# A change to a kernel

A Trainium2 kernel in raw Bass. Each change is traced through the code before it is run; then its result is given, and at the end why.

## The inputs

From the reference program:

~~~python
kernel_name = 'mk_xattn_ffn_d2_seqx_r8_19fb0f'
~~~

The reference program's inputs, by name, type and shape:

~~~text
x: float32 [16, 128, 256]
ctx_2048: float32 [16, 128, 256]
L0_ffn_base_w: float32 [256, 256]
L0_ffn_base_b: float32 [256]
L0_ffn_router_w: float32 [8, 256]
L0_ffn_router_b: float32 [8]
L0_ffn_lora_A: float32 [8, 256, 16]
L0_ffn_lora_B: float32 [8, 16, 256]
L1_xattn_gamma: float32 []
L1_ffn_w1: float32 [1024, 256]
L1_ffn_w2: float32 [256, 1024]
L1_ffn_gamma: float32 [256]
~~~

## The kernel

This version passes the check below. Parts that the changes do not touch are left out, as marked.

~~~python
from contextlib import ExitStack
import concourse.bass as bass
from concourse import mybir
F32 = mybir.dt.float32
BF16 = mybir.dt.bfloat16
U32 = mybir.dt.uint32
I32 = mybir.dt.int32
ALU = mybir.AluOpType
ACT = mybir.ActivationFunctionType
AX = mybir.AxisListType
NB = 16
P = 128
D = 256
DH = 16
H0 = D // DH
H1 = P // DH
FT = D // P
NE = 8
ER = 128
NFF = D + ER + NE
HID = 1024
HT = HID // P
PARTS = 3
RUN = PARTS * DH
STK = 6 * DH
STM = STK + 2
G = 4
LN_EPS = 1e-5
RMS_EPS = 1e-6
QEPS = 1e-5
SCALE = DH ** -0.5
MASKED = -1e30
ROUND = 12582912.0
LORA_SCALE = 2.0
Q_SINGLE = (0, 0, 1)
K_SINGLE = (0, 1, 0)
LOAD, PREP, SCORE0, MID, SCORE1, LATE = 3, 2, 1, 0, -1, -2
FIRST, LAST = -PREP, NB - 1 - LATE
W_ITERATIONS = (0, 1)
LOOP = (1 - LATE, NB - LOAD)
X_GROUPS = ((0, 1), (1, 2), (2, 4), (4, NB))
S_ORDER = [SCORE0] * (H0 // G) + [SCORE1] * H1
ST_ORDER = [MID] * (H0 // G) + [LATE] * H1
T_MAX1, T_MAX0, T_XH1, T_Q0, T_GATED, T_BACK = range(6)
T_ORDER = [LATE, SCORE0, MID, PREP, MID, LATE]
UT_ORDER = [MID, LATE]
def active(t, offset):
    return not isinstance(t, int) or 0 <= t + offset < NB
def ordinal(order, n, t):
    start = t if isinstance(t, int) else LOOP[0]
    before = sum(active(u, o) for u in range(FIRST, start) for o in order)
    here = sum(active(t, o) for o in order[:n])
    return before + here if isinstance(t, int) else (t - LOOP[0]) * len(order) + before + here
class Steps:
    def __init__(self, engine, sem, b, per):
        self.engine, self.sem, self.at = engine, sem, b * per
    def done(self, instruction):
        instruction.then_inc(self.sem, 1)
        self.at = self.at + 1
        return self
    def wait(self):
        self.engine.wait_ge(self.sem, self.at)
def head_column(h):
    return (h % H1) * FT + h // H1
def column_head(c):
    return (c % FT) * H1 + c // FT
def program(nc, x, kv, w_ff, base_b, router_b, lora_b, attn_gamma, w1, w2, mlp_gamma, out):
    with ExitStack() as ctx:
        def sb(name, shape, dt=F32):
            return ctx.enter_context(nc.sbuf_tensor(name, shape, dt))
        def bank(name, shape, dt=F32):
            return ctx.enter_context(nc.psum_tensor(name, shape, dt))
        def sem(name):
            return ctx.enter_context(nc.semaphore(name))
        k_parts = nc.dram_tensor("k_parts", [NB, 2, P, PARTS * D], BF16, kind="Internal").ap()
        q0_parts = nc.dram_tensor("q0_parts", [NB, P, PARTS * D], BF16, kind="Internal").ap()
        q1_parts = nc.dram_tensor("q1_parts", [NB, P, PARTS * D], BF16, kind="Internal").ap()
# ... lines 78 to 85 left out
        wff_sb = sb("wff_sb", [P, FT, NFF])
        lora_b_sb = sb("lora_b_sb", [ER, D])
        base_b_all = sb("base_b_all", [P, D])
        router_b_all = sb("router_b_all", [P, NE])
# ... lines 90 to 147 left out
        xh1_t = sb("xh1_t", [P, FT, P])
        logits = sb("logits", [P, NE])
# ... lines 150 to 185 left out
        ps_ff = bank("ps_ff", [P, 512])
        ps_ut = bank("ps_ut", [P, 512])
# ... lines 188 to 190 left out
        consts_ready = sem("consts_ready")
# ... lines 192 to 233 left out
        ut_read = sem("ut_read")
        xh1_turned = sem("xh1_turned")
        ff_ready = sem("ff_ready")
        router_step = sem("router_step")
# ... lines 238 to 257 left out
        STREAM_DONE = sum(active(u, o) for u in range(FIRST, LAST + 1) for o in T_ORDER)
        block = ctx.enter_context(nc.Block())
        def stream(b):
            return xs[:, b * D:(b + 1) * D] if isinstance(b, int) else xs[:, bass.ts(b, D)]
        def iterations(engine, body):
            for t in range(FIRST, LOOP[0]):
                body(t, t % 2)
            with engine.Fori(0, (LOOP[1] - LOOP[0]) // 2) as turn:
                body(turn * 2 + LOOP[0], LOOP[0] % 2)
                body(turn * 2 + (LOOP[0] + 1), (LOOP[0] + 1) % 2)
            for t in range(LOOP[1], LAST + 1):
                body(t, t % 2)
        def plain(engine):
            engine.sem_inc(waited, 1)
        def run_rows(parts):
            return bass.AP(parts.tensor, parts.offset, [[D, RUN], [DH * PARTS * D, H1], [1, D]])
        def single_rows(parts, part):
            return bass.AP(parts.tensor, parts.offset + part * D,
                           [[PARTS * D, DH], [DH * PARTS * D, H1], [1, D]])
        def load_stack(sp, stack, odd, parts, singles, landed):
            view = stack[:, odd, :].rearrange("r (h l) -> r h l", h=H1)
            sp.dma_start(view[0:RUN], run_rows(parts)).then_inc(landed, 16)
            for n, part in enumerate(singles):
                r = RUN + n * DH
                sp.dma_start(view[r:r + DH], single_rows(parts, part)).then_inc(landed, 16)
        @block.sync
        def _(sp):
            def load_kv(b):
                sp.wait_ge(k_split_step, b * 4)
                sp.wait_ge(v0_placed, b)
                sp.dma_start(kv_in[:, :, :], kv[b]).then_inc(kv_landed, 16)
            def load_v1(b):
                sp.wait_ge(v1_placed, b)
                sp.dma_start(v1_in[:, :], kv[b, :, 0, :]).then_inc(v1_landed, 16)
            def store_k(b):
                sp.wait_ge(k_split_step, b * 4 + 4)
                sp.dma_start(k_parts[b].rearrange("l p c -> p l c"),
                             k_split[:, :, :, :].rearrange("p l t c -> p l (t c)")).then_inc(k_parts_out, 16)
            def store_q0(t):
                b = t + PREP
                sp.wait_ge(t_read, ordinal(T_ORDER, T_Q0, t) + 1)
                sp.dma_start(q0_parts[b], q0_t[:, :, :].rearrange("p t c -> p (t c)")).then_inc(q0_parts_out, 16)
            def store_q1(b):
                sp.wait_ge(ln2_step, b * 8 + 8)
                sp.dma_start(q1_parts[b], q1_split[:, :, :].rearrange("p t c -> p (t c)")).then_inc(q1_parts_out, 16)
            def load_stacks0(b, odd):
                if not (isinstance(b, int) and b < 2):
                    sp.wait_ge(pv0_done, b - 1)
                sp.wait_ge(k_parts_out, b * 16 + 16)
                load_stack(sp, k0, odd, k_parts[b, 0], [PARTS - 1 - n for n in K_SINGLE], k0_landed)
                sp.wait_ge(q0_parts_out, b * 16 + 16)
                load_stack(sp, q0, odd, q0_parts[b], Q_SINGLE, q0_landed)
            def load_k1(b, odd):
                if not (isinstance(b, int) and b < 2):
                    sp.wait_ge(pv1_done, b - 1)
                load_stack(sp, k1, odd, k_parts[b, 1], [PARTS - 1 - n for n in K_SINGLE], k1_landed)
            def load_q1(b, odd):
                sp.wait_ge(q1_parts_out, b * 16 + 16)
                load_stack(sp, q1, odd, q1_parts[b], Q_SINGLE, q1_landed)
            def max0_rows(t, odd):
                sp.wait_ge(t_read, ordinal(T_ORDER, T_MAX0, t) + 1)
                for n in range(2):
                    sp.dma_start(q0[STK + n:STK + n + 1, odd, :].rearrange("r (c q) -> r c q", c=H0),
                                 max0_t[n * H0:(n + 1) * H0, :]).then_inc(max0_landed, 16)
            def max1_rows(t, odd):
                sp.wait_ge(t_read, ordinal(T_ORDER, T_MAX1, t) + 1)
                for n in range(2):
                    sp.dma_start(q1[STK + n:STK + n + 1, odd, :].rearrange("r (h q) -> r h q", h=H1),
                                 max1_t[n * H1:(n + 1) * H1, :, :].rearrange("h f q -> h (f q)")).then_inc(max1_landed, 16)
# ... lines 327 to 330 left out
            for dst, src in ((wff_sb[:, :, :], w_ff.rearrange("(k p) n -> p k n", p=P)),
                             (lora_b_sb[:, :], lora_b),
                             (base_b_all[:, :], base_b.partition_broadcast(P)),
                             (router_b_all[:, :], router_b.partition_broadcast(P)),
                             (attn_gamma_all[:, :], attn_gamma.partition_broadcast(P)),
                             (mlp_gamma_all[:, :], mlp_gamma.partition_broadcast(P))):
                sp.dma_start(dst, src).then_inc(weights_in, 16)
            def body(t, odd):
                if active(t, LATE):
                    max1_rows(t, (odd + LATE) % 2)
                if active(t, SCORE1):
                    store_q1(t + SCORE1)
                    load_k1(t + SCORE1, (odd + SCORE1) % 2)
                    load_q1(t + SCORE1, (odd + SCORE1) % 2)
                if active(t, SCORE0):
                    max0_rows(t, (odd + SCORE0) % 2)
                if active(t, SCORE1):
                    load_v1(t + SCORE1)
                if active(t, PREP):
                    store_k(t + PREP)
                if active(t, LOAD):
                    load_kv(t + LOAD)
                if active(t, PREP):
                    store_q0(t)
                    load_stacks0(t + PREP, (odd + PREP) % 2)
                if isinstance(t, int) and t == FIRST:
                    sp.dma_start(w1_sb[:, :].rearrange("p (k n) -> p k n", k=FT),
                                 w1.rearrange("(k p) n -> p k n", p=P)).then_inc(mlp_weights_in, 16)
# ... lines 359 to 366 left out
        def _(pool):
            for tile, value in ((ident, 0.0), (ident_bf, 0.0), (mask_q, 0.0), (mask_k, 0.0)):
                pool.memset(tile[:], value).then_inc(masks_zeroed, 1)
            pool.iota(iota8_i[:, :], pattern=[[1, NE]], base=0, channel_multiplier=0).then_inc(masks_zeroed, 1)
            pool.wait_ge(masks_zeroed, 5)
            step = Steps(pool, consts_ready, 0, 11)
# ... lines 373 to 389 left out
            def split_k_high(b):
                pool.wait_ge(kv_landed, b * 16 + 16)
                pool.wait_ge(k_parts_out, b * 16)
                step = Steps(pool, k_split_step, b, 4)
                plain(pool)
                step.done(pool.tensor_scalar(k_split[:, :, 2, :], kv_in[:, :, :], 1.0, None, ALU.mult)).wait()
                step.done(pool.tensor_tensor(k_rest[:, :, :], kv_in[:, :, :], k_split[:, :, 2, :], ALU.subtract))
            def split_k_mid(b):
                step = Steps(pool, k_split_step, b, 4)
                step.at = step.at + 2
                step.wait()
                plain(pool)
                step.done(pool.tensor_scalar(k_split[:, :, 1, :], k_rest[:, :, :], 1.0, None, ALU.mult))
            def split_k_low(b):
                step = Steps(pool, k_split_step, b, 4)
                step.at = step.at + 3
                step.wait()
                step.done(pool.tensor_tensor(k_split[:, :, 0, :], k_rest[:, :, :], k_split[:, :, 1, :], ALU.subtract))
            def place_v0(b, odd):
                pool.wait_ge(kv_landed, b * 16 + 16)
                if not (isinstance(b, int) and b < 2):
                    pool.wait_ge(pv0_done, b - 1)
                plain(pool)
                pool.tensor_scalar(v0[:, odd, :, 0:DH], kv_in[:, 1, :].rearrange("p (h d) -> p h d", d=DH), 1.0, None,
                                   ALU.mult).then_inc(v0_placed, 1)
            def place_v1(b):
                pool.wait_ge(v1_landed, b * 16 + 16)
                pool.wait_ge(pv1_done, b)
                plain(pool)
                pool.tensor_scalar(v1[:, :, 0:DH], v1_in[:, :].rearrange("p (h d) -> p h d", d=DH), 1.0, None,
                                   ALU.mult).then_inc(v1_placed, 1)
            def rstd(b, per, ln_step, after, mv, var, out_, sem_, steps):
                pool.wait_ge(ln_step, b * per + after)
                step = Steps(pool, sem_, b, steps)
                plain(pool)
                step.done(pool.tensor_scalar(var[:, :], mv[:, 1:2], LN_EPS, None, ALU.add)).wait()
                step.done(pool.tensor_tensor(out_[:, :], var[:, :], neg_half[:, :], ALU.pow))
                return step
            def mid(b):
                step = rstd(b, 5, ln1_step, 4, mv1, var1, rstd1, rstd1_step, 3)
                if isinstance(b, int) and b == 0:
                    pool.wait_ge(weights_in, 6 * 16)
                pool.wait_ge(ln2_step, b * 8)
                step.done(pool.tensor_tensor(x1b[:, :], x1[:, :], base_b_all[:, :], ALU.add))
            def body(t, odd):
                if active(t, PREP):
                    split_k_high(t + PREP)
                    rstd(t + PREP, 7, ln0_step, 2, mv0, var0, rstd0, rstd0_step, 2)
                    split_k_mid(t + PREP)
                if active(t, MID):
                    mid(t + MID)
                if active(t, PREP):
                    split_k_low(t + PREP)
                    place_v0(t + PREP, (odd + PREP) % 2)
                if active(t, MID):
                    rstd(t + MID, 8, ln2_step, 3, mv2, var2, rstd2, rstd2_step, 2)
                if active(t, SCORE1):
                    place_v1(t + SCORE1)
            iterations(pool, body)
            with pool.Fori(0, NB) as b:
# ... lines 450 to 452 left out
                step.done(pool.tensor_scalar(rms_in[:, :], mv3[:, 1:2], 1.0 + RMS_EPS, LN_EPS * RMS_EPS, ALU.mult,
                                             ALU.add)).wait()
                step.done(pool.tensor_tensor(rms[:, :], rms_in[:, :], neg_half[:, :], ALU.pow))
        @block.tensor
        def _(pe):
            pe.wait_ge(consts_ready, 11)
            def take_t(use, t):
                n = ordinal(T_ORDER, use, t)
                if not (isinstance(n, int) and n == 0):
                    pe.wait_ge(t_read, n)
            def take_ut(use, t):
                n = ordinal(UT_ORDER, use, t)
                if not (isinstance(n, int) and n == 0):
                    pe.wait_ge(ut_read, n)
            def take_s(use, t, order, freed):
                n = ordinal(order, use, t)
                if not (isinstance(n, int) and n < 2):
                    pe.wait_ge(freed, n - 1)
            def scores1(t, odd, h):
                b = t + SCORE1
                odd = (odd + SCORE1) % 2
                if h == 0:
                    pe.wait_ge(k1_landed, b * 64 + 64)
                    pe.wait_ge(q1_landed, b * 64 + 64)
                take_s(H0 // G + h, t, S_ORDER, s_reduced)
                for f in range(FT):
                    last = pe.matmul(ps_s[h % 2][:, f * D:(f + 1) * D], q1[0:STK, odd, h * D + f * P:h * D + (f + 1) * P],
                                     k1[0:STK, odd, h * D:(h + 1) * D], start=(f == 0), stop=True, skip_group_check=True)
                last.then_inc(s_ready, 1)
            def scores1_t(t, odd, h):
                b = t + LATE
                odd = (odd + LATE) % 2
                if h == 0:
                    pe.wait_ge(max1_landed, b * 32 + 32)
                take_s(H0 // G + h, t, ST_ORDER, st_exped)
                for f in range(FT):
                    last = pe.matmul(ps_st[h % 2][:, f * D:(f + 1) * D], k1[0:STM, odd, h * D + f * P:h * D + (f + 1) * P],
                                     q1[0:STM, odd, h * D:(h + 1) * D], start=(f == 0), stop=True, skip_group_check=True)
                last.then_inc(st_ready, 1)
            def scores0(t, odd, g):
                b = t + SCORE0
                odd = (odd + SCORE0) % 2
                if g == 0:
                    pe.wait_ge(k0_landed, b * 64 + 64)
                    pe.wait_ge(q0_landed, b * 64 + 64)
                take_s(g, t, S_ORDER, s_reduced)
                out_ = ps_s[g % 2]
                pe.matmul(out_[:, :], ident_bf[:, :], mask_q[:, :, :].rearrange("p g k -> p (g k)"), start=True,
                          stop=False, skip_group_check=True)
                for j in range(G):
                    c = (g * G + j) * P
                    last = pe.matmul(out_[:, j * P:(j + 1) * P], q0[0:STK, odd, c:c + P], k0[0:STK, odd, c:c + P], start=False,
                                     stop=(j == G - 1), skip_group_check=True)
                last.then_inc(s_ready, 1)
            def scores0_t(t, odd, g):
                b = t + MID
                if g == 0:
                    pe.wait_ge(max0_landed, b * 32 + 32)
                take_s(g, t, ST_ORDER, st_exped)
                out_ = ps_st[g % 2]
                pe.matmul(out_[:, :], ident_bf[:, :], mask_k[:, :, :].rearrange("p g k -> p (g k)"), start=True,
                          stop=False, skip_group_check=True)
                for j in range(G):
                    c = (g * G + j) * P
                    last = pe.matmul(out_[:, j * P:(j + 1) * P], k0[0:STM, odd, c:c + P], q0[0:STM, odd, c:c + P], start=False,
                                     stop=(j == G - 1), skip_group_check=True)
                last.then_inc(st_ready, 1)
            def pv0(t, odd, g):
                b = t + MID
                if g == 0:
                    pe.wait_ge(v0_placed, b + 1)
                    pe.wait_ge(u0_copied, b)
                    if not (isinstance(t, int) and t + LATE - 1 < 0):
                        pe.wait_ge(u1_copied, t + LATE)
                pe.wait_ge(st_exped, ordinal(ST_ORDER, g, t) + 1)
                for j in range(G):
                    h = column_head(g * G + j)
                    last = pe.matmul(ps_u[32 * j:32 * j + 32, g * P:(g + 1) * P],
                                     v0[:, odd, h, :],
                                     p0[:, g, j * P:(j + 1) * P], start=True, stop=True, skip_group_check=True)
                if g == H0 // G - 1:
                    last.then_inc(pv0_done, 1)
            def pv1(t, g):
                b = t + LATE
                if g == 0:
                    pe.wait_ge(v1_placed, b + 1)
                    pe.wait_ge(u0_copied, NB if isinstance(t, int) and t >= NB else t + MID + 1)
                    pe.wait_ge(u1_copied, b)
                pe.wait_ge(st_exped, ordinal(ST_ORDER, H0 // G + g * G + G - 1, t) + 1)
                for f in range(FT):
                    for j in range(G):
                        h = g * G + j
                        last = pe.matmul(ps_u[32 * j:32 * j + 32, g * D:(g + 1) * D],
                                         v1[:, f * H1 + h, :],
                                         p1[:, h, f * D:(f + 1) * D], start=(f == 0), stop=(f == FT - 1),
                                         skip_group_check=True)
                if g == H1 // G - 1:
                    last.then_inc(pv1_done, 1)
            def turn_u0(t):
                b = t + MID
                pe.wait_ge(u0_copied, b + 1)
                take_ut(0, t)
                for g in range(H0 // G):
                    last = pe.transpose(ps_ut[:, g * P:(g + 1) * P], u0[:, g, :], ident[:, :])
                last.then_inc(ut0_turned, 1)
            def turn_u1(t):
                b = t + LATE
                pe.wait_ge(u1_copied, b + 1)
                take_ut(1, t)
                for f in range(FT):
                    for g in range(H1 // G):
                        n = f * (H1 // G) + g
                        last = pe.transpose(ps_ut[:, n * P:(n + 1) * P], u1[:, g, f * P:(f + 1) * P], ident[:, :])
                last.then_inc(ut1_turned, 1)
            def turn_max1(t):
                b = t + LATE
                pe.wait_ge(max1_step, b * 2 + 2)
                take_t(T_MAX1, t)
                for f in range(FT):
                    last = pe.transpose(ps_t_h[0:2 * H1, f, :], max1_split[:, f, :, :].rearrange("p s h -> p (s h)"),
                                        ident_bf[:, :])
                last.then_inc(max1_turned, 1)
            def turn_max0(t):
                b = t + SCORE0
                pe.wait_ge(max0_step, b * 2 + 2)
                take_t(T_MAX0, t)
                pe.transpose(ps_t_h[0:2 * H0, 0, :], max0_split[:, :, :].rearrange("p s h -> p (s h)"),
                             ident_bf[:, :]).then_inc(max0_turned, 1)
            def moe(t):
                b = t + MID
                pe.wait_ge(ln1_step, b * 5 + 5)
                take_t(T_XH1, t)
                for f in range(FT):
                    last = pe.transpose(ps_t[:, f * P:(f + 1) * P], xh1[:, f * P:(f + 1) * P], ident[:, :])
                last.then_inc(xh1_turned, 1)
                pe.wait_ge(t_read, ordinal(T_ORDER, T_XH1, t) + 1)
                pe.wait_ge(ln2_step, b * 8)
                if isinstance(b, int) and b == 0:
                    pe.wait_ge(weights_in, 6 * 16)
                    pe.wait_ge(w_step, 3)
                for f in range(FT):
                    last = pe.matmul(ps_ff[:, 0:NFF], xh1_t[:, f, :], wff_sb[:, f, :], start=(f == 0), stop=False,
                                     skip_group_check=True)
                last.then_inc(ff_ready, 1)
            def lora(t):
                b = t + MID
                pe.wait_ge(router_step, b * 12 + 12)
                take_t(T_GATED, t)
                pe.transpose(ps_t[:, 0:P], gated[:, :], ident[:, :]).then_inc(gated_turned, 1)
                pe.wait_ge(t_read, ordinal(T_ORDER, T_GATED, t) + 1)
                pe.matmul(ps_ff[:, 0:D], gated_t[:, :], lora_b_sb[:, :], start=False, stop=True,
                          skip_group_check=True).then_inc(lora_done, 1)
            def turn_q0(t):
                b = t + PREP
                pe.wait_ge(ln0_step, b * 7 + 7)
                take_t(T_Q0, t)
                for part in range(PARTS):
                    for f in range(FT):
                        last = pe.transpose(ps_t_h[:, part * FT + f, :], q0_split[:, part, f * P:(f + 1) * P],
                                            ident_bf[:, :])
                last.then_inc(q0_turned, 1)
            def turn_back(t):
                b = t + LATE
                pe.wait_ge(ut_read, ordinal(UT_ORDER, 1, t) + 1)
                take_t(T_BACK, t)
                for f in range(FT):
                    last = pe.transpose(ps_t[:, f * P:(f + 1) * P], a1[:, f, :], ident[:, :])
                last.then_inc(back_turned, 1)
            def body(t, odd):
                late, mid_, first, second = active(t, LATE), active(t, MID), active(t, SCORE0), active(t, SCORE1)
                if mid_:
                    scores0_t(t, odd, 0)
                    scores0_t(t, odd, 1)
                if late:
                    turn_max1(t)
                if first:
                    scores0(t, odd, 0)
                if mid_:
                    scores0_t(t, odd, 2)
                if first:
                    scores0(t, odd, 1)
                if mid_:
                    scores0_t(t, odd, 3)
                    pv0(t, odd, 0)
                if first:
                    scores0(t, odd, 2)
                if mid_:
                    for g in range(1, H0 // G):
                        pv0(t, odd, g)
                    turn_u0(t)
                if first:
                    scores0(t, odd, 3)
                for h in range(G):
                    if late:
                        scores1_t(t, odd, h)
                if first:
                    turn_max0(t)
                if mid_:
                    moe(t)
                for h in range(G):
                    if late:
                        scores1_t(t, odd, G + h)
                    if h == 0 and active(t, PREP):
                        turn_q0(t)
                    if second and h < G - 1:
                        scores1(t, odd, h)
                if late:
                    pv1(t, 0)
                if second:
                    scores1(t, odd, G - 1)
                if mid_:
                    lora(t)
                if second:
                    scores1(t, odd, G)
                if late:
                    pv1(t, 1)
                if second:
                    scores1(t, odd, G + 1)
                if late:
                    turn_u1(t)
                if second:
                    scores1(t, odd, G + 2)
                if late:
                    turn_back(t)
                if second:
                    scores1(t, odd, G + 3)
                if isinstance(t, int) and t == FIRST + 1:
                    pe.wait_ge(w_step, 2)
                    pe.matmul(ps_ff[:, 0:2], ones[:, :], w_sum[:, :], start=True, stop=True).then_inc(w_total, 1)
            iterations(pe, body)
            def turn_input(b):
                pe.wait_ge(in_step, b * 10 + 9)
                for f in range(FT):
                    last = pe.transpose(ps_t_h[:, f, :], xq[:, f * P:(f + 1) * P], ident_bf[:, :])
                last.then_inc(xq_turned, 1)
            def up(b):
                pe.wait_ge(in_step, b * 10 + 10)
                pe.wait_ge(gelu_done, b * 2)
                for n in range(2):
                    for f in range(FT):
                        last = pe.matmul(ps_st[n][:, :], xq_t[:, f, :], w1_q[:, f, n * 512:(n + 1) * 512],
                                         start=(f == 0), stop=(f == FT - 1))
                    last.then_inc(hid_ready, 1)
            def turn_hidden(b):
                pe.wait_ge(out_step, b * 8 + 6)
                for k in range(HT):
                    last = pe.transpose(ps_ut_bf[:, k, :], hq[:, k * P:(k + 1) * P], ident_bf[:, :])
                last.then_inc(hq_turned, 1)
            def down(b):
                pe.wait_ge(out_step, b * 8 + 7)
                for k in range(HT):
                    last = pe.matmul(ps_ff[:, 0:D], hq_t[:, k, :], w2_q[:, k, :], start=(k == 0), stop=(k == HT - 1))
                last.then_inc(y_ready, 1)
            def mlp(b):
                turn_hidden(b)
                turn_input(b + 1)
                down(b)
                up(b + 1)
# ... lines 711 to 719 left out
        def _(act):
            def exp0(t, g):
                b = t + MID
                if g == 0:
                    act.wait_ge(pv0_done, b)
                act.wait_ge(st_ready, ordinal(ST_ORDER, g, t) + 1)
                act.activation(p0[:, g, :], ps_st[g % 2][:, :], ACT.Exp, scale=SCALE).then_inc(st_exped, 1)
            def exp1(t, h):
                b = t + LATE
                if h == 0:
                    act.wait_ge(pv1_done, b)
                act.wait_ge(st_ready, ordinal(ST_ORDER, H0 // G + h, t) + 1)
                act.activation(p1[:, h, :], ps_st[h % 2][:, :], ACT.Exp, scale=SCALE).then_inc(st_exped, 1)
            def round_weight(n, w):
                act.wait_ge(w_step, 5)
                act.activation(w[:, :], w[:, :], ACT.Identity, scale=w_scale[:, n:n + 1],
                               bias=round_all[:, :]).then_inc(w_rounded, 1)
            def body(t, odd):
                late, mid_ = active(t, LATE), active(t, MID)
                b, bl = t + MID, t + LATE
                if mid_:
                    exp0(t, 0)
                    exp0(t, 1)
                if late:
                    act.wait_ge(max1_turned, bl + 1)
                    act.wait_ge(max1_landed, bl * 32)
                    act.copy(max1_t[:, :, :], ps_t_h[0:2 * H1, 0:FT, :]).then_inc(t_read, 1)
                if mid_:
                    exp0(t, 2)
                    exp0(t, 3)
                    act.wait_ge(pv0_done, b + 1)
                    act.wait_ge(ut0_turned, b)
                    act.copy(u0[:, :, :].rearrange("p g q -> p (g q)"), ps_u[:, :]).then_inc(u0_copied, 1)
                if late:
                    for h in range(G):
                        exp1(t, h)
                if active(t, SCORE0):
                    act.wait_ge(max0_turned, t + SCORE0 + 1)
                    act.wait_ge(max0_landed, (t + SCORE0) * 32)
                    act.copy(max0_t[:, :], ps_t_h[0:2 * H0, 0, :]).then_inc(t_read, 1)
                if mid_:
                    act.wait_ge(xh1_turned, b + 1)
                    act.copy(xh1_t[:, :, :].rearrange("p f q -> p (f q)"), ps_t[:, 0:D]).then_inc(t_read, 1)
                if late:
                    exp1(t, G)
                if mid_:
                    act.wait_ge(router_step, b * 12 + 3)
                    act.activation(e2[:, :], gap[:, :], ACT.Exp).then_inc(e2_ready, 1)
                if active(t, PREP):
                    act.wait_ge(q0_turned, t + PREP + 1)
                    act.wait_ge(q0_parts_out, (t + PREP) * 16)
                    act.copy(q0_t[:, :, :].rearrange("p t c -> p (t c)"), ps_t_bf[:, 0:PARTS * D]).then_inc(t_read, 1)
                if late:
                    for h in range(G + 1, H1):
                        exp1(t, h)
                if mid_:
                    act.wait_ge(gated_turned, b + 1)
                    act.copy(gated_t[:, :], ps_t[:, 0:P]).then_inc(t_read, 1)
                if late:
                    act.wait_ge(pv1_done, bl + 1)
                    act.wait_ge(ut1_turned, bl)
                    act.copy(u1[:, :, :].rearrange("p g q -> p (g q)"), ps_u[:, :]).then_inc(u1_copied, 1)
                if isinstance(t, int) and t in W_ITERATIONS:
                    n = W_ITERATIONS.index(t)
                    round_weight(n, (w1_sb, w2_sb)[n])
            iterations(act, body)
            def round_input(b):
                act.wait_ge(in_step, b * 10 + 8)
                act.activation(xr[:, :], xn[:, :], ACT.Identity, scale=qscale[:, 0:1], bias=round_all[:, :]).then_inc(xr_ready, 1)
            def gelu(b):
                for n in range(2):
                    act.wait_ge(hid_ready, b * 2 + n + 1)
                    act.activation(hid[:, n * 512:(n + 1) * 512], ps_st[n][:, :], ACT.Gelu,
                                   scale=dequant[:, 0:1]).then_inc(gelu_done, 1)
            def round_hidden(b):
                act.wait_ge(out_step, b * 8 + 4)
                act.activation(hr[:, :], hid[:, :], ACT.Identity, scale=qscale[:, 1:2], bias=round_all[:, :]).then_inc(hr_ready, 1)
            def mlp(b):
                round_hidden(b)
                round_input(b + 1)
                gelu(b + 1)
# ... lines 801 to 807 left out
        def _(dve):
            def row_stats(step, src, stats, mv):
                plain(dve)
                step.done(dve.bn_stats(stats[:, :], src)).wait()
                plain(dve)
                step.done(dve.bn_aggr(mv[:, :], stats[:, :]))
            def split_q(step, xh, rest, split):
                step.done(dve.tensor_copy(split[:, 0, :], xh[:, :])).wait()
                step.done(dve.tensor_tensor(rest[:, :], xh[:, :], split[:, 0, :], ALU.subtract)).wait()
                step.done(dve.tensor_copy(split[:, 1, :], rest[:, :])).wait()
                step.done(dve.tensor_tensor(split[:, 2, :], rest[:, :], split[:, 1, :], ALU.subtract))
            def normalise(out_, src, mv, rstd):
                return dve.tensor_scalar(out_[:, :], src, mv[:, 0:1], rstd[:, :], ALU.subtract, ALU.mult)
            def prep0_stats(b):
                group = next(i for i, (_, end) in enumerate(X_GROUPS) if b < end) if isinstance(b, int) else -1
                dve.wait_ge(x_landed[group], 16)
                row_stats(Steps(dve, ln0_step, b, 7), stream(b), stats0, mv0)
            def prep0(b):
                step = Steps(dve, ln0_step, b, 7)
                step.at = step.at + 2
                dve.wait_ge(rstd0_step, b * 2 + 2)
                dve.wait_ge(q0_turned, b)
                step.done(normalise(xh0, stream(b), mv0, rstd0)).wait()
                split_q(step, xh0, rest0, q0_split)
            def maxima(t, order, use, out_, src):
                dve.wait_ge(s_ready, ordinal(order, use, t) + 1)
                dve.tensor_reduce(out_, src, AX.X, ALU.max, negate=True).then_inc(s_reduced, 1)
            def split_max(step, top_, high, low):
                step.done(dve.tensor_copy(high, top_)).wait()
                step.done(dve.tensor_tensor(low, top_, high, ALU.subtract))
            def maxima0(t, g):
                maxima(t, S_ORDER, g, max0[:, g * G:(g + 1) * G], ps_s[g % 2][:, :].rearrange("p (j k) -> p j k", j=G))
            def maxima1(t, h):
                maxima(t, S_ORDER, H0 // G + h, max1[:, :, h], ps_s[h % 2][:, :].rearrange("p (f k) -> p f k", f=FT))
            def split_max0(t):
                b = t + SCORE0
                dve.wait_ge(s_reduced, ordinal(S_ORDER, H0 // G - 1, t) + 1)
                dve.wait_ge(max0_turned, b)
                split_max(Steps(dve, max0_step, b, 2), max0[:, :], max0_split[:, 0, :], max0_split[:, 1, :])
            def split_max1(t):
                b = t + SCORE1
                dve.wait_ge(s_reduced, ordinal(S_ORDER, H0 // G + H1 - 1, t) + 1)
                dve.wait_ge(max1_turned, b)
                split_max(Steps(dve, max1_step, b, 2), max1[:, :, :], max1_split[:, :, 0, :], max1_split[:, :, 1, :])
            def attention0_out(t):
                b = t + MID
                step = Steps(dve, ln1_step, b, 5)
                dve.wait_ge(ut0_turned, b + 1)
                ut = ps_ut[:, :].rearrange("p (c w) -> p c w", c=H0)
                step.done(dve.reciprocal(rz0[:, :], ut[:, :, DH])).wait()
                dve.tensor_tensor(a0[:, :].rearrange("p (f h d) -> p h f d", f=FT, d=DH),
                                  ps_ut[:, :].rearrange("p (h f w) -> p h f w", h=H1, f=FT)[:, :, :, 0:DH],
                                  rz0[:, :].rearrange("p (h f) -> p h f", f=FT).unsqueeze(3).broadcast_to([P, H1, FT, DH]),
                                  ALU.mult).then_inc(ut_read, 1)
                dve.wait_ge(ut_read, ordinal(UT_ORDER, 0, t) + 1)
                dve.wait_ge(rstd1_step, b * 3)
                step.done(dve.tensor_tensor(x1[:, :], a0[:, :], stream(b), ALU.add)).wait()
                row_stats(step, x1[:, :], stats1, mv1)
            def ln1(b):
                step = Steps(dve, ln1_step, b, 5)
                step.at = step.at + 4
                dve.wait_ge(rstd1_step, b * 3 + 2)
                dve.wait_ge(xh1_turned, b)
                step.done(normalise(xh1, x1[:, :], mv1, rstd1))
            def router(b):
                step = Steps(dve, router_step, b, 12)
                dve.wait_ge(ff_ready, b + 1)
                if isinstance(b, int) and b == 0:
                    dve.wait_ge(weights_in, 6 * 16)
                    dve.wait_ge(consts_ready, 11)
                step.done(dve.tensor_tensor(logits[:, :], ps_ff[:, D + ER:NFF], router_b_all[:, :], ALU.add)).wait()
                plain(dve)
                step.done(dve.max(top[:, :], logits[:, :])).wait()
                step.done(dve.tensor_tensor(gap[:, :], top[:, 1:2], top[:, 0:1], ALU.subtract))
                plain(dve)
                step.done(dve.max_index(top_i[:, :], top[:, :], logits[:, :]))
            def route(b):
                step = Steps(dve, router_step, b, 12)
                step.at = step.at + 4
                step.wait()
                step.done(dve.tensor_copy(top_if[:, :], top_i[:, 0:2]))
                dve.wait_ge(e2_ready, b + 1)
                step.done(dve.tensor_scalar(esum[:, :], e2[:, :], 1.0, 1.0 / LORA_SCALE, ALU.add, ALU.mult)).wait()
                step.done(dve.reciprocal(gate1[:, :], esum[:, :])).wait()
                step.done(dve.tensor_tensor(gate2[:, :], e2[:, :], gate1[:, :], ALU.mult)).wait()
                step.done(dve.tensor_scalar(pick1[:, :], iota8[:, :], top_if[:, 0:1], gate1[:, :], ALU.is_equal, ALU.mult))
                step.done(dve.tensor_scalar(pick2[:, :], iota8[:, :], top_if[:, 1:2], gate2[:, :], ALU.is_equal, ALU.mult)).wait()
                step.done(dve.tensor_tensor(gates[:, :], pick1[:, :], pick2[:, :], ALU.add)).wait()
                dve.wait_ge(gated_turned, b)
                step.done(dve.tensor_tensor(gated[:, :].rearrange("p (e r) -> p e r", e=NE),
                                            ps_ff[:, D:D + ER].rearrange("p (e r) -> p e r", e=NE),
                                            gates[:, :].unsqueeze(2).broadcast_to([P, NE, ER // NE]), ALU.mult))
            def moe_out(b):
                step = Steps(dve, ln2_step, b, 8)
                dve.wait_ge(lora_done, b + 1)
                dve.wait_ge(rstd1_step, b * 3 + 3)
                here = stream(b)
                step.done(dve.tensor_tensor(here, ps_ff[:, 0:D], x1b[:, :], ALU.add)).wait()
                row_stats(step, here, stats2, mv2)
            def ln2(b):
                here = stream(b)
                step = Steps(dve, ln2_step, b, 8)
                step.at = step.at + 3
                dve.wait_ge(rstd2_step, b * 2 + 2)
                dve.wait_ge(q1_parts_out, b * 16)
                step.done(normalise(xh2, here, mv2, rstd2)).wait()
                split_q(step, xh2, rest2, q1_split)
            def attention1_out(t):
                b = t + LATE
                step = Steps(dve, norm1_step, b, 2)
                dve.wait_ge(ut1_turned, b + 1)
                ut = ps_ut[:, :].rearrange("p (c w) -> p c w", c=FT * H1)
                step.done(dve.reciprocal(rz1[:, :], ut[:, :, DH])).wait()
                step.done(dve.tensor_scalar(rzg1[:, :], rz1[:, :], attn_gamma_all[:, 0:1], None, ALU.mult)).wait()
                dve.tensor_tensor(a1[:, :, :].rearrange("p f (h d) -> p (f h) d", d=DH), ut[:, :, 0:DH],
                                  rzg1[:, :].unsqueeze(2).broadcast_to([P, FT * H1, DH]), ALU.mult).then_inc(ut_read, 1)
            def stream_out(t):
                b = t + LATE
                dve.wait_ge(back_turned, b + 1)
                here = stream(b)
                dve.tensor_tensor(here, ps_t[:, 0:D], here, ALU.add).then_inc(t_read, 1)
            def weight_scales():
                step = Steps(dve, w_step, 0, 5)
                dve.wait_ge(mlp_weights_in, 32)
                for n, w in enumerate((w1_sb, w2_sb)):
                    step.done(dve.tensor_reduce(w_sum[:, n:n + 1], w[:, :], AX.X, ALU.add, apply_absolute_value=True))
                dve.wait_ge(w_total, 1)
                step.done(dve.tensor_scalar(w_mean[:, :], ps_ff[:, 0:2], 1.0 / (D * HID), QEPS, ALU.mult, ALU.max)).wait()
                step.done(dve.reciprocal(w_scale[:, :], w_mean[:, :]))
                step.done(dve.memset(round_all[:, :], ROUND))
            def clip_weight(n, w_q, w):
                step = Steps(dve, wq_step, n, 2)
                flat = w_q[:, :, :].rearrange("p k n -> p (k n)")
                dve.wait_ge(w_rounded, n + 1)
                step.done(dve.tensor_scalar(flat, w[:, :], ROUND, 1.0, ALU.subtract, ALU.min)).wait()
                step.done(dve.tensor_scalar(flat, flat, -1.0, None, ALU.max))
            def body(t, odd):
                late, mid_, first, second = active(t, LATE), active(t, MID), active(t, SCORE0), active(t, SCORE1)
                if second:
                    ln2(t + SCORE1)
                if active(t, PREP):
                    prep0_stats(t + PREP)
                if first:
                    maxima0(t, 0)
                    maxima0(t, 1)
                    maxima0(t, 2)
                if mid_:
                    attention0_out(t)
                if first:
                    maxima0(t, 3)
                    split_max0(t)
                if mid_:
                    ln1(t + MID)
                if active(t, PREP):
                    prep0(t + PREP)
                if mid_:
                    router(t + MID)
                    route(t + MID)
                if second:
                    maxima1(t, 0)
                    maxima1(t, 1)
                    maxima1(t, 2)
                if mid_:
                    moe_out(t + MID)
                if second:
                    maxima1(t, 3)
                    maxima1(t, 4)
                    maxima1(t, 5)
                if late:
                    attention1_out(t)
                if second:
                    maxima1(t, 6)
                    maxima1(t, 7)
                    split_max1(t)
                if late:
                    stream_out(t)
                if isinstance(t, int) and t == FIRST + 1:
                    weight_scales()
                if isinstance(t, int) and t in W_ITERATIONS:
                    n = W_ITERATIONS.index(t)
                    clip_weight(n, (w1_q, w2_q)[n], (w1_sb, w2_sb)[n])
            iterations(dve, body)
            def quant_scales(step, n, src, row_scale, weight_scale):
                step.done(dve.tensor_reduce(amax[:, n:n + 1], src, AX.X, ALU.max, apply_absolute_value=True)).wait()
                if row_scale is None:
                    step.done(dve.tensor_scalar(amax_c[:, n:n + 1], amax[:, n:n + 1], QEPS, None, ALU.max)).wait()
                else:
                    step.done(dve.tensor_scalar(amax_c[:, n:n + 1], amax[:, n:n + 1], row_scale, QEPS, ALU.mult,
                                                ALU.max)).wait()
                step.done(dve.reciprocal(arec[:, n:n + 1], amax_c[:, n:n + 1])).wait()
                if row_scale is None:
                    step.done(dve.tensor_scalar(qscale[:, n:n + 1], arec[:, n:n + 1], 127.0, None, ALU.mult))
                else:
# ... lines 1001 to 1012 left out
            def quant_input(b):
                step = Steps(dve, in_step, b, 10)
                step.at = step.at + 8
                dve.wait_ge(xr_ready, b + 1)
                step.done(dve.tensor_scalar(xq[:, :], xr[:, :], ROUND, 127.0, ALU.subtract, ALU.min))
            def copy_input(b):
                step = Steps(dve, in_step, b, 10)
                step.at = step.at + 9
                dve.wait_ge(xq_turned, b + 1)
                step.done(dve.tensor_scalar(xq_t[:, :, :].rearrange("p f q -> p (f q)"), ps_t_bf[:, 0:D], -128.0, None, ALU.max))
            def scale_hidden(b):
                dve.wait_ge(gelu_done, b * 2 + 2)
                quant_scales(Steps(dve, out_step, b, 8), 1, hid[:, :], None, w_mean[:, 1:2])
            def quant_hidden(b):
                step = Steps(dve, out_step, b, 8)
                step.at = step.at + 5
                dve.wait_ge(hr_ready, b + 1)
                step.done(dve.tensor_scalar(hq[:, :], hr[:, :], ROUND, 127.0, ALU.subtract, ALU.min))
            def copy_hidden(b):
                step = Steps(dve, out_step, b, 8)
                step.at = step.at + 6
                dve.wait_ge(hq_turned, b + 1)
                step.done(dve.tensor_scalar(hq_t[:, :, :].rearrange("p k q -> p (k q)"),
                                            ps_ut_bf.rearrange("p k q -> p (k q)"), -128.0, None, ALU.max))
            def add_output(b):
                step = Steps(dve, out_step, b, 8)
                step.at = step.at + 7
                dve.wait_ge(y_ready, b + 1)
                dve.wait_ge(stored, b * 16)
                step.done(dve.scalar_tensor_tensor(out=y[:, :], in0=ps_ff[:, 0:D], scalar=dequant[:, 1:2], in1=stream(b),
                                                   op0=ALU.mult, op1=ALU.add))
            def mlp(b):
                scale_hidden(b)
                scale_input(b + 1)
                quant_hidden(b)
                quant_input(b + 1)
                copy_hidden(b)
                copy_input(b + 1)
                add_output(b)
# ... lines 1052 to 1061 left out
def kernel(**inputs):
# ... lines 1063 to 1067 left out
    turned = c.reshape(NB, P, FT, P).transpose(0, 3, 2, 1).reshape(NB, P, D)
    lora_a = a["L0_ffn_lora_A"].transpose(1, 0, 2).reshape(D, ER)
    arrays = {
        "x": a["x"],
# ... lines 1072 to 1074 left out
        "router_b": a["L0_ffn_router_b"],
        "lora_b": a["L0_ffn_lora_B"].reshape(ER, D),
        "attn_gamma": a["L1_xattn_gamma"].reshape(1),
        "w1": a["L1_ffn_w1"].T,
        "w2": a["L1_ffn_w2"].T,
        "mlp_gamma": a["L1_ffn_gamma"],
    }
    nc = bacc.Bacc("TRN2", target_bir_lowering=False, num_devices=1)
    aps = {}
    for name, v in arrays.items():
        arrays[name] = v = np.ascontiguousarray(v)
        aps[name] = nc.dram_tensor(f"in_{name}", v.shape, mybir.dt.from_np(v.dtype), kind="ExternalInput").ap()
    out = nc.dram_tensor("out", (NB, P, D), F32, kind="ExternalOutput").ap()
# ... lines 1088 to 1091 left out
~~~

## The check

Each version is built for the chip and then run in the instruction-level simulator with its race detector on. The run must end, and the outputs must be finite and agree with the reference within bounds. A version can fail by a data race, a semaphore race, a deadlock, NaN or inf, wrong values, a read of memory that it has not written, or a refusal by the build. The simulator fills memory that was never written with NaN and refuses most reads of bytes that still belong to an earlier tile.

## Change 1, to the kernel above

~~~diff
--- before.py
+++ after.py
@@ -586,19 +586,24 @@
                     last = pe.transpose(ps_t[:, f * P:(f + 1) * P], xh1[:, f * P:(f + 1) * P], ident[:, :])
                 last.then_inc(xh1_turned, 1)
                 pe.wait_ge(t_read, ordinal(T_ORDER, T_XH1, t) + 1)
+                pe.wait_ge(ut_read, ordinal(UT_ORDER, 0, t) + 1)
                 pe.wait_ge(ln2_step, b * 8)
                 if isinstance(b, int) and b == 0:
                     pe.wait_ge(weights_in, 6 * 16)
                     pe.wait_ge(w_step, 3)
                 for f in range(FT):
-                    last = pe.matmul(ps_ff[:, 0:NFF], xh1_t[:, f, :], wff_sb[:, f, :], start=(f == 0), stop=False,
-                                     skip_group_check=True)
+                    last = pe.matmul(ps_ut[:, 0:NFF - D], xh1_t[:, f, :], wff_sb[:, f, D:NFF], start=(f == 0),
+                                     stop=(f == FT - 1), skip_group_check=True)
                 last.then_inc(ff_ready, 1)
-            def lora(t):
+                for f in range(FT):
+                    pe.matmul(ps_ff[:, 0:D], xh1_t[:, f, :], wff_sb[:, f, 0:D], start=(f == 0), stop=False,
+                              skip_group_check=True)
+            def turn_gated(t):
                 b = t + MID
                 pe.wait_ge(router_step, b * 12 + 12)
                 take_t(T_GATED, t)
                 pe.transpose(ps_t[:, 0:P], gated[:, :], ident[:, :]).then_inc(gated_turned, 1)
+            def lora(t):
                 pe.wait_ge(t_read, ordinal(T_ORDER, T_GATED, t) + 1)
                 pe.matmul(ps_ff[:, 0:D], gated_t[:, :], lora_b_sb[:, :], start=False, stop=True,
                           skip_group_check=True).then_inc(lora_done, 1)
@@ -623,22 +628,21 @@
                 if mid_:
                     scores0_t(t, odd, 0)
                     scores0_t(t, odd, 1)
+                if first:
+                    scores0(t, odd, 0)
+                if mid_:
+                    scores0_t(t, odd, 2)
                 if late:
                     turn_max1(t)
                 if first:
-                    scores0(t, odd, 0)
-                if mid_:
-                    scores0_t(t, odd, 2)
-                if first:
                     scores0(t, odd, 1)
                 if mid_:
                     scores0_t(t, odd, 3)
-                    pv0(t, odd, 0)
+                    for g in range(H0 // G):
+                        pv0(t, odd, g)
                 if first:
                     scores0(t, odd, 2)
                 if mid_:
-                    for g in range(1, H0 // G):
-                        pv0(t, odd, g)
                     turn_u0(t)
                 if first:
                     scores0(t, odd, 3)
@@ -649,33 +653,39 @@
                     turn_max0(t)
                 if mid_:
                     moe(t)
-                for h in range(G):
+                if late:
+                    scores1_t(t, odd, G)
+                if active(t, PREP):
+                    turn_q0(t)
+                for h in range(2):
+                    if second:
+                        scores1(t, odd, h)
                     if late:
-                        scores1_t(t, odd, G + h)
-                    if h == 0 and active(t, PREP):
-                        turn_q0(t)
-                    if second and h < G - 1:
-                        scores1(t, odd, h)
+                        scores1_t(t, odd, G + 1 + h)
+                if late:
+                    scores1_t(t, odd, H1 - 1)
+                if mid_:
+                    turn_gated(t)
                 if late:
                     pv1(t, 0)
-                if second:
-                    scores1(t, odd, G - 1)
                 if mid_:
                     lora(t)
                 if second:
-                    scores1(t, odd, G)
+                    scores1(t, odd, 2)
                 if late:
                     pv1(t, 1)
                 if second:
-                    scores1(t, odd, G + 1)
+                    scores1(t, odd, 3)
+                    scores1(t, odd, 4)
                 if late:
                     turn_u1(t)
                 if second:
-                    scores1(t, odd, G + 2)
+                    scores1(t, odd, 5)
                 if late:
                     turn_back(t)
                 if second:
-                    scores1(t, odd, G + 3)
+                    scores1(t, odd, 6)
+                    scores1(t, odd, 7)
                 if isinstance(t, int) and t == FIRST + 1:
                     pe.wait_ge(w_step, 2)
                     pe.matmul(ps_ff[:, 0:2], ones[:, :], w_sum[:, :], start=True, stop=True).then_inc(w_total, 1)
@@ -740,12 +750,12 @@
                 if mid_:
                     exp0(t, 0)
                     exp0(t, 1)
+                    exp0(t, 2)
                 if late:
                     act.wait_ge(max1_turned, bl + 1)
                     act.wait_ge(max1_landed, bl * 32)
                     act.copy(max1_t[:, :, :], ps_t_h[0:2 * H1, 0:FT, :]).then_inc(t_read, 1)
                 if mid_:
-                    exp0(t, 2)
                     exp0(t, 3)
                     act.wait_ge(pv0_done, b + 1)
                     act.wait_ge(ut0_turned, b)
@@ -770,12 +780,13 @@
                     act.wait_ge(q0_parts_out, (t + PREP) * 16)
                     act.copy(q0_t[:, :, :].rearrange("p t c -> p (t c)"), ps_t_bf[:, 0:PARTS * D]).then_inc(t_read, 1)
                 if late:
-                    for h in range(G + 1, H1):
-                        exp1(t, h)
+                    exp1(t, G + 1)
+                    exp1(t, G + 2)
                 if mid_:
                     act.wait_ge(gated_turned, b + 1)
                     act.copy(gated_t[:, :], ps_t[:, 0:P]).then_inc(t_read, 1)
                 if late:
+                    exp1(t, G + 3)
                     act.wait_ge(pv1_done, bl + 1)
                     act.wait_ge(ut1_turned, bl)
                     act.copy(u1[:, :, :].rearrange("p g q -> p (g q)"), ps_u[:, :]).then_inc(u1_copied, 1)
@@ -875,7 +886,7 @@
                 if isinstance(b, int) and b == 0:
                     dve.wait_ge(weights_in, 6 * 16)
                     dve.wait_ge(consts_ready, 11)
-                step.done(dve.tensor_tensor(logits[:, :], ps_ff[:, D + ER:NFF], router_b_all[:, :], ALU.add)).wait()
+                step.done(dve.tensor_tensor(logits[:, :], ps_ut[:, ER:ER + NE], router_b_all[:, :], ALU.add)).wait()
                 plain(dve)
                 step.done(dve.max(top[:, :], logits[:, :])).wait()
                 step.done(dve.tensor_tensor(gap[:, :], top[:, 1:2], top[:, 0:1], ALU.subtract))
@@ -895,7 +906,7 @@
                 step.done(dve.tensor_tensor(gates[:, :], pick1[:, :], pick2[:, :], ALU.add)).wait()
                 dve.wait_ge(gated_turned, b)
                 step.done(dve.tensor_tensor(gated[:, :].rearrange("p (e r) -> p e r", e=NE),
-                                            ps_ff[:, D:D + ER].rearrange("p (e r) -> p e r", e=NE),
+                                            ps_ut[:, 0:ER].rearrange("p (e r) -> p e r", e=NE),
                                             gates[:, :].unsqueeze(2).broadcast_to([P, NE, ER // NE]), ALU.mult))
             def moe_out(b):
                 step = Steps(dve, ln2_step, b, 8)
@@ -966,16 +977,16 @@
                 if second:
                     maxima1(t, 0)
                     maxima1(t, 1)
-                    maxima1(t, 2)
                 if mid_:
                     moe_out(t + MID)
                 if second:
+                    maxima1(t, 2)
                     maxima1(t, 3)
                     maxima1(t, 4)
-                    maxima1(t, 5)
                 if late:
                     attention1_out(t)
                 if second:
+                    maxima1(t, 5)
                     maxima1(t, 6)
                     maxima1(t, 7)
                     split_max1(t)
~~~

### Trace

1. The hunks in the diff's order.
   - `moe`: adds a `ut_read` wait. The 136 router and LoRA-A columns go to `ps_ut[:, 0:136]`, and `ff_ready` fires there. The 256 base columns go to `ps_ff[:, 0:D]` afterwards. The transpose of `gated` becomes `turn_gated`.
   - PE `body`, first half: `turn_max1` moves behind `scores0_t 2`, and all four `pv0` run before `scores0 2`.
   - PE `body`, second half: `scores1`, `scores1_t`, `turn_gated`, `pv1`, `lora`, `turn_u1` and `turn_back` are reordered.
   - ACT: `exp0 2` goes before the `max1_t` copy, and `exp1 7` goes after the `gated_t` copy.
   - DVE: `logits` reads `ps_ut[:, 128:136]` and `gated` reads `ps_ut[:, 0:128]`. `moe_out` follows `maxima1 1`, and `attention1_out` follows `maxima1 4`.

2. Operands. `wff_sb[:, f, D:NFF]` is 392-256 = 136 columns. `ps_ut` is [P, 512] fp32, one 2 KiB bank, so the output fits one bank. LoRA columns were D..D+ER and are now 0..127; router columns are 128..135. Both DVE reads match. Each has one PSUM tensor input and one SBUF input, all starting at partition 0, so the limit of one PSUM tensor input in the Trainium skill's PSUM page holds.

3. Flags. The `ps_ut` group is start at f=0 and stop at f=1. The first write clears only its bank's bits. The `ps_ff` group starts in its own bank, and `lora` with `start=False` adds over 0:256, whose bits are set by the base matmuls. Between them PE writes `ps_t`, `ps_st`, `ps_s` and `ps_u`, none of them `ps_ff`. The one-off `ps_ff[:, 0:2]` matmul at t=-1 precedes t=0, and `w_step >= 3` at b=0 covers its reader. The sums are unchanged.

4. Does `moe` overwrite `ps_ut` while `attention0_out` reads it? The a0 instruction carries `.then_inc(ut_read, 1)`, and the reciprocal before it is waited for through `ln1_step`. At t=0 the new wait is ordinal 0+1 = 1; at t=1 it is 2; at t=2 it is 3. At t=3, the first loop trip, the earlier uses are t=0:1, t=1:1, t=2:2, so ordinal 4 and the wait is 5. Each equals the count after that iteration's a0. Closed.

5. Does the next writer of `ps_ut` overtake the router's reads? `turn_u1` waits with `take_ut(1, t)`, which counts only the a0 and a1 reads. The gated read is router step 12. `turn_gated` has `pe.wait_ge(router_step, b * 12 + 12)` and stands before `turn_u1` on PE. Step 1, the logits read, is waited for on DVE before later steps. At t=0 and t=1 there is no `turn_u1`; the next writer is `turn_u0` of t+1, also after `turn_gated`. At t=16 and 17 no `moe` runs. The MLP's `turn_hidden` comes later still on PE. Closed in every case.

6. `ff_ready` now fires before the base matmuls. Who reads their result? Only `moe_out`, after `lora_done`. The Trainium skill's TensorE page says MATMULs complete in program order, so `lora_done` covers them. They overwrite what `moe_out(b-1)` read; `ln2_step >= b*8` holds that back. The router reads `ps_ut` while PE writes `ps_ff`: two banks, no collision. The late readers of `xh1_t` are followed on PE by the next `xh1_turned` transpose, which the ACT copy waits for.

7. `ps_t` order. PE issues max1, max0, xh1, q0, gated, back, which is T_ORDER. ACT copies in that order, and DVE's `stream_out` is last. Every `take_t` waits for all earlier reads, so increments from ACT and DVE cannot swap. `pv1 0` now lies between `turn_gated` and `lora`, but it writes `ps_u`.

8. First-half cycle check, all stages active. PE: ST0 ST1 S0 ST2 max1 S1 ST3 pv0 S2 u0 S3. ACT: exp 0, 1, 2, max1 copy, exp 3, u0 copy. ST2 needs exp 0; exp 2 needs ST2, issued before max1; ST3 needs exp 1; exp 3 follows the max1 copy, whose transpose precedes ST3. S2 needs DVE's maximum 0 and S3 needs maximum 1; maximum 3 follows `attention0_out`, which needs `turn_u0`, before S3. `turn_max1` needs `split_max1` and `stream_out` of t-1, both at the end of the previous DVE body. No cycle.

9. Second half on ACT. PE: ST4..7, max0, moe, ST8, q0, S4, ST9, S5, ST10, ST11, gated, pv1 0, lora. ST10 needs exp of ST8, before the `e2` wait. ST11 needs exp of ST9, which follows `e2` (router step 3, fed by `ff_ready`) and the q0 copy (fed by `turn_q0`); both feeders precede. `turn_gated` needs route, which needs `e2_ready`. The gated copy needs exps of ST9 and ST10, both issued. The last exp needs ST11, issued. `pv1 1` then finds all eight exps. No cycle.

10. Second half on DVE. After route: maxima1 0, 1, moe_out, 2, 3, 4, attention1_out, 5, 6, 7. PE: lora, S6, pv1 1, S7, S8, u1, S9, back, S10, S11. Does S6 meet a full buffer? It needs maximum 1_0, after route, whose inputs are earlier. S7 needs 1_1. S8 needs 1_2, behind `moe_out`, whose `lora_done` is already issued. `attention1_out` needs `turn_u1`, and DVE first needs S8, issued before it. S9 needs 1_3, S10 needs 1_4. `turn_back` needs `attention1_out`. S11 needs 1_5, available after S9. No cycle.

11. Other queues. SP's `max1_rows` waits for the max1 copy, whose transpose waits for nothing later from SP. `load_k1(t-1)` asks `pv1_done >= t-2`, previous iteration. `load_stacks0(t+2)` asks `pv0_done >= t+1`; all `scores0_t` reads of that slot precede the last `pv0` on PE. `v1_placed` for `pv1` comes from Pool at t-1. `mid` on Pool needs `ln1_step` 4, from `attention0_out`, and `rstd1_step` 3 feeds `moe_out`.

12. Edge trips. t=-1: S0..S3, max0, q0 and the one-off `ps_ff[:, 0:2]` matmul only; no new wait. t=1: mid and second without late; S6 waits for 1_0, S8 for 1_2 after `moe_out`, lora issued. t=16: late and second only; S4 of this trip waits on reads of the previous scores, and PE issues five `scores1` before `turn_u1`, matching DVE's five maxima. t=17: late only. `pv1` asks `u0_copied >= 16`, met at t=15.

13. Shared data under overlap: `exp1 7` may run beside `pv1 0`, which reads only `p1` heads 0..3, guarded by the fourth exp. Banks `ps_st` and `ps_u` differ. `pv0 0` still waits for `u0_copied` and `u1_copied`.

14. Left-out lines (parts of kernel, quant_scales, scale_input) hold the `ps_t`/`ps_ut` alias views and the MLP prologue; the printed uses are in order. The riskiest new access is `turn_u1` over `ps_ut` after the gated read, closed by `pe.wait_ge(router_step, b * 12 + 12)` in `turn_gated`. No fault was found, so the forecast is a pass.

Verdict before the run: it passes the check (chance of passing: 90 in 100).

### Result

The version passed the check.

## Why change 1 passed

A near version failed with a data race:

~~~text
PsumBankConflict: PSUM bank conflict (core 0): DVE READ(ps_ff) and the earlier PE WRITE(ps_ff) both use PSUM bank 6, partitions 0-31, and nothing orders them: the earlier instruction is PE instruction #101 and engine DVE is only synchronized with PE instructions through #99.
Prior Instruction I-1128 :  PE Matmult out=[dt.float32@ps_ff_set:[[512, 128], [1, 256]]] in=[dt.float32@wff_sb_set+392:[[784, 128], [1, 256]], dt.float32@xh1_t_set+128:[[256, 128], [1, 128]]] start_tensor_calc=False stop_tensor_calc=False tile_size=(128, 128) tile_position=(0, 0) 
[cut]
~~~

From that version to this one:

~~~diff
--- before.py
+++ after.py
@@ -587,4 +587,5 @@
                 last.then_inc(xh1_turned, 1)
                 pe.wait_ge(t_read, ordinal(T_ORDER, T_XH1, t) + 1)
+                pe.wait_ge(ut_read, ordinal(UT_ORDER, 0, t) + 1)
                 pe.wait_ge(ln2_step, b * 8)
                 if isinstance(b, int) and b == 0:
@@ -592,9 +593,9 @@
                     pe.wait_ge(w_step, 3)
                 for f in range(FT):
-                    last = pe.matmul(ps_ff[:, D:NFF], xh1_t[:, f, :], wff_sb[:, f, D:NFF], start=(f == 0),
+                    last = pe.matmul(ps_ut[:, 0:NFF - D], xh1_t[:, f, :], wff_sb[:, f, D:NFF], start=(f == 0),
                                      stop=(f == FT - 1), skip_group_check=True)
                 last.then_inc(ff_ready, 1)
                 for f in range(FT):
-                    pe.matmul(ps_ff[:, 0:D], xh1_t[:, f, :], wff_sb[:, f, 0:D], start=False, stop=False,
+                    pe.matmul(ps_ff[:, 0:D], xh1_t[:, f, :], wff_sb[:, f, 0:D], start=(f == 0), stop=False,
                               skip_group_check=True)
             def turn_gated(t):
@@ -886,5 +887,5 @@
                     dve.wait_ge(weights_in, 6 * 16)
                     dve.wait_ge(consts_ready, 11)
-                step.done(dve.tensor_tensor(logits[:, :], ps_ff[:, D + ER:NFF], router_b_all[:, :], ALU.add)).wait()
+                step.done(dve.tensor_tensor(logits[:, :], ps_ut[:, ER:ER + NE], router_b_all[:, :], ALU.add)).wait()
                 plain(dve)
                 step.done(dve.max(top[:, :], logits[:, :])).wait()
@@ -906,5 +907,5 @@
                 dve.wait_ge(gated_turned, b)
                 step.done(dve.tensor_tensor(gated[:, :].rearrange("p (e r) -> p e r", e=NE),
-                                            ps_ff[:, D:D + ER].rearrange("p (e r) -> p e r", e=NE),
+                                            ps_ut[:, 0:ER].rearrange("p (e r) -> p e r", e=NE),
                                             gates[:, :].unsqueeze(2).broadcast_to([P, NE, ER // NE]), ALU.mult))
             def moe_out(b):
~~~

The easiest place to break is `moe`. `ff_ready` now fires after the 136 router and LoRA-A columns, and the base matmuls into `ps_ff[:, 0:D]` follow while DVE reads the early result. The reads stay legal because that result sits in another tensor: `pe.matmul(ps_ut[:, 0:NFF - D], ...)`, read as `ps_ut[:, ER:ER + NE]` and `ps_ut[:, 0:ER]`.

The near version kept those columns in `ps_ff[:, D:NFF]`. Its message names a PE write of 256 columns with `wff_sb_set+392`, the f=1 base matmul, as #101. DVE was synchronized only through #99, likely the matmul carrying `ff_ready`. The DVE read is likely `logits`; the message does not name it. The columns are disjoint, but the message's rule is per bank. The Trainium skill's PSUM page agrees: a TensorE write and a VectorE read collide in one bank and quadrant even at disjoint columns.

The original kernel was protected by one NFF-wide matmul pair with `ff_ready` on its last matmul.

The borrowed bank needs two guards. The new `pe.wait_ge(ut_read, ordinal(UT_ORDER, 0, t) + 1)` holds the write behind the `a0` read. `pe.wait_ge(router_step, b * 12 + 12)` in `turn_gated` precedes every later writer of `ps_ut`.

On a chip. No chip run of this version is shown, and a pass in the simulator leaves that open.

The trace in hindsight. The forecast was right. Step 6 decided it: "The router reads `ps_ut` while PE writes `ps_ff`: two banks, no collision" is exactly what the near version lacked. Steps 4 and 5 close the two ends of the borrowed bank; the recounted waits are 1, 2, 3 and 5 at t=0, 1, 2 and 3. The queue orders of steps 8 to 10 also recount correctly, with five `scores1` before `turn_u1` and five maxima before `attention1_out`. Step 14 ranks `turn_u1` as the riskiest access, while the near run failed at the base write beside the router read. The alias views and the MLP prologue rest on left-out lines; the pass settles them for the simulator only.

To carry over. When a semaphore is moved ahead of later matmuls so that a VectorE read can start early, check that those matmuls write a different PSUM bank from the read, and that the borrowed bank is guarded against its previous readers and its next writer.
